# A change to a kernel

A Trainium2 kernel in Tile for eight cores. Each change is traced through the code before it is run; then its result is given, and at the end why.

## The inputs

From the reference program:

~~~python
kernel_name = 'mk_xattn_seq_d1_seqx_r4_086c36'
~~~

The reference program's inputs, by name, type and shape, before any split over the cores:

~~~text
x: bfloat16 [8, 256, 256]
ctx_1024: bfloat16 [8, 77, 256]
L0_xattn_wq: bfloat16 [256, 256]
L0_xattn_bq: bfloat16 [256]
L0_xattn_wk: bfloat16 [256, 256]
L0_xattn_bk: bfloat16 [256]
L0_xattn_wv: bfloat16 [256, 256]
L0_xattn_bv: bfloat16 [256]
L0_xattn_wo: bfloat16 [256, 256]
L0_xattn_bo: bfloat16 [256]
L0_xattn_ln1_g: bfloat16 [256]
L0_xattn_ln1_b: bfloat16 [256]
L0_xattn_ln2_g: bfloat16 [256]
L0_xattn_ln2_b: bfloat16 [256]
L0_xattn_w1: bfloat16 [256, 1024]
L0_xattn_b1: bfloat16 [1024]
L0_xattn_w2: bfloat16 [1024, 256]
L0_xattn_b2: bfloat16 [256]
~~~

## The kernel

This version passes the check below.

~~~python
import concourse.bass as bass
import concourse.tile as tile
from concourse import mybir
from concourse.kernels.custom_comms.operand import get_peer_info
from concourse.libnrt import ArmIdentity
from concourse.masks import make_identity
BF = mybir.dt.bfloat16
F32 = mybir.dt.float32
ALU = mybir.AluOpType
ACTF = mybir.ActivationFunctionType
AX = mybir.AxisListType
ET = mybir.EngineType
POOL = mybir.EngineType.Pool
NODE = 128
SK = 77
KA = 64
KB = SK - KA
RB = 8 * KB
HD = 16
E = 256
EPS = 1e-5
P = 128
WARM = 16
def input_shard_spec():
    batch = ("core_a", "core_b", "hbm")
    return {"x": (batch, None, None), "ctx_1024": (batch, None, None)}
def kernel(tc: tile.TileContext, ins: dict, outs: list) -> None:
    nc = tc.nc
    out = outs[0]
    w = {k.replace("L0_xattn_", ""): v for k, v in ins.items()}
    V, A, G, T, S = nc.vector, nc.scalar, nc.gpsimd, nc.tensor, nc.sync
    with (
        tc.sbuf_pool(name="sb", bufs=1) as sb,
        tc.psum_pool(name="ps", bufs=1) as ps,
    ):
        y = [sb.tile([P, 8, E], BF, name=f"y{h}") for h in range(2)]
        own = [y[h][:, 0, :] for h in range(2)]
        recv = [y[h][:, 1:8, :] for h in range(2)]
        x = [sb.tile([P, E], BF, name=f"x{h}") for h in range(2)]
        ctx = sb.tile([P, E], BF, name="ctx")
        wq = sb.tile([P, 2, E], BF, name="wq")
        wk = sb.tile([P, 2, E], BF, name="wk")
        wv = sb.tile([P, 2, E], BF, name="wv")
        wo = sb.tile([P, 2, E], BF, name="wo")
        w1 = sb.tile([P, 2, 4 * E], BF, name="w1")
        w2 = sb.tile([P, 8, E], BF, name="w2")
        col = {
            k: sb.tile([P, 2], BF, name=f"c_{k}") for k in ("ln1_g", "ln1_b", "bq", "bk", "bv")
        }
        b1r = sb.tile([P, 4 * E], BF, name="b1r")
        b2b = sb.tile([P, E], BF, name="b2b")
        res = sb.tile([P, P], F32, name="res")
        bor = sb.tile([P, E], BF, name="bor")
        g2b = sb.tile([P, E], BF, name="g2b")
        b2r = sb.tile([P, E], BF, name="b2r")
        ones = sb.tile([P, P], BF, name="ones")
        ident = sb.tile([P, P], BF, name="ident")
        dmy = sb.tile([P, E], BF, name="dmy")
        mask8 = sb.tile([P, 8], BF, name="mask8")
        maskB = sb.tile([P, 8], F32, name="maskB")
        maskV = sb.tile([P, 2, 16], F32, name="maskV")
        maskK = sb.tile([P, 8, KA], BF, name="maskK")
        selA = sb.tile([P, 8, KA], BF, name="selA")
        selB = sb.tile([P, 8, KB], BF, name="selB")
        vA = sb.tile([P, 16, HD + 1], BF, name="vA")
        vB = sb.tile([P, 16, HD + 1], BF, name="vB")
        def wview(a):
            return a[:, :].rearrange("(k p) n -> p k n", p=P)
        def cview(a):
            return a[:].rearrange("(m p) -> p m", p=P)
        def loadc(eng, k):
            eng.dma_start(out=col[k][:], in_=cview(w[k]))
        mneg = sb.tile([P, 4, P], BF, name="mneg")
        region = tc.manual_schedule(engines={ET.PE, ET.DVE, ET.Activation, ET.Pool, ET.SP})
        region.__enter__()
        bank = lambda b, shape, dt, name: ps.tile(shape, dt, name=name, tag=f"b{b}", bufs=1)
        S.dma_start(out=ctx[:SK], in_=w["ctx_1024"][0])
        S.dma_start(out=x[0][:], in_=w["x"][0, 0:P, :])
        S.dma_start(out=wk[:], in_=wview(w["wk"]))
        S.dma_start(out=x[1][:], in_=w["x"][0, P : 2 * P, :])
        loadc(S, "bk")
        S.dma_start(out=wq[:], in_=wview(w["wq"]))
        loadc(S, "bq")
        S.dma_start(out=wv[:], in_=wview(w["wv"]))
        A.preload_act_table_set("natural_log_exp_and_others")
        loadc(G, "ln1_g")
        loadc(G, "ln1_b")
        V.memset(dmy[:], 0.0)
        nhalf = sb.tile([P, 1], F32, name="nhalf")
        st = sb.tile([P, 5, 9], F32, name="st")
        V.memset(st[:, :, 6:8], 0.0)
        V.memset(st[:, :, 8:9], E * EPS)
        V.memset(nhalf[:], -0.5)
        V.memset(mask8[:], 1.0)
        V.memset(maskB[:], 1.0)
        V.memset(maskV[:], 0.0)
        V.memset(maskV[0:KA, 0, 0:16:2], 1.0)
        V.memset(maskV[KA:P, 0, 1:16:2], 1.0)
        V.memset(mneg[:], 0.0)
        V.memset(ones[:], 1.0)
        V.tensor_copy(b1r[:].rearrange("p (a b) -> p a b", a=4), dmy[:].unsqueeze(1).to_broadcast([P, 4, E]))
        V.tensor_copy(bor[:], dmy[:])
        V.tensor_copy(b2r[:], dmy[:])
        def band(t, n):
            G.affine_select(
                out=t[:], in_=t[:], compare_op=ALU.is_ge, fill=0.0, base=0, pattern=[[-n, 8]], channel_multiplier=1
            )
            G.affine_select(
                out=t[:], in_=t[:], compare_op=ALU.is_ge, fill=0.0, base=n - 1, pattern=[[n, 8]], channel_multiplier=-1
            )
        band(mask8, HD)
        make_identity(nc, ident[:])
        gf = sb.tile([P, 2], F32, name="gf")
        G.tensor_copy(maskK[:], mask8[:].unsqueeze(2).to_broadcast([P, 8, KA]))
        G.tensor_copy(gf[:], col["ln1_g"][:])
        G.tensor_copy(selA[:], ident[:, :8].unsqueeze(2).to_broadcast([P, 8, KA]))
        G.tensor_copy(selB[:], ident[:, :8].unsqueeze(2).to_broadcast([P, 8, KB]))
        band(maskB, KB)
        G.memset(vA[:], 0.0)
        G.tensor_copy(vA[:, :, HD], maskV[:, 0, :])
        S.dma_start(out=bor[0:1, :], in_=w["bo"][:].unsqueeze(0))
        loadc(S, "bv")
        S.dma_start(out=b1r[0:1, :], in_=w["b1"][:].unsqueeze(0))
        S.dma_start(out=wo[:], in_=wview(w["wo"]))
        S.dma_start(out=w1[:], in_=wview(w["w1"]))
        S.dma_start(out=g2b[:], in_=w["ln2_g"][:].unsqueeze(0).to_broadcast([P, E]))
        S.dma_start(out=b2r[0:1, :], in_=w["ln2_b"][:].unsqueeze(0))
        S.dma_start(out=b2b[:], in_=w["b2"][:].unsqueeze(0).to_broadcast([P, E]))
        S.dma_start(out=w2[:], in_=wview(w["w2"]))
        dps = bank(7, [P, E], F32, "dps")
        def spin(n, c):
            for _ in range(n):
                T.matmul(dps[:, :c], dmy[:, :P], dmy[:, :c], start=True, stop=True)
        spin(15, E)
        mv = sb.tile([P, 3, 2], F32, name="mv")
        lv = sb.tile([P, 3], F32, name="lv")
        rstd = sb.tile([P, 3], F32, name="rstd")
        rows = [ctx[:SK], x[0][:], x[1][:]]
        hat = [sb.tile([P, E], BF, name=f"hat{i}") for i in range(3)]
        npart = [SK, P, P]
        tT = [[sb.tile([P, npart[i]], BF, name=f"tT{i}{k}") for k in range(2)] for i in range(3)]
        def stats(i):
            V.bn_stats(st[: npart[i], i, 0:6], rows[i])
        def aggr(i):
            n = npart[i]
            V.bn_aggr(mv[:n, i, :], st[:n, i, :])
        def rsq(i):
            n = npart[i]
            A.activation(lv[:n, i : i + 1], mv[:n, i, 1:2], ACTF.Ln)
            A.activation(rstd[:n, i : i + 1], lv[:n, i : i + 1], ACTF.Exp, scale=-0.5)
        def norm(eng, i):
            n = npart[i]
            eng.tensor_scalar(
                hat[i][:n], rows[i], mv[:n, i, 0:1], rstd[:n, i : i + 1], ALU.subtract, ALU.mult
            )
        def flip(i, tp):
            n = npart[i]
            for k in range(2):
                T.transpose(tp[k], hat[i][:n, k * P : (k + 1) * P], ident[:n, :n])
        def gain(eng, i, k, tp):
            if eng is V:
                V.tensor_scalar(
                    tT[i][k][:], tp[k], col["ln1_g"][:, k : k + 1], col["ln1_b"][:, k : k + 1], ALU.mult, ALU.add
                )
            else:
                A.activation(
                    tT[i][k][:], tp[k], ACTF.Identity, scale=gf[:, k : k + 1], bias=col["ln1_b"][:, k : k + 1]
                )
        qT = [[sb.tile([P, P], BF, name=f"qT{h}{m}") for m in range(2)] for h in range(2)]
        def project_q(h, m, qps):
            for k in range(2):
                T.matmul(qps, wq[:, k, m * P : (m + 1) * P], tT[1 + h][k][:], start=k == 0, stop=k == 1)
        def evac_q(eng, h, m, qps):
            b = col["bq"][:, m : m + 1]
            if eng is V:
                V.tensor_scalar(qT[h][m][:], qps, b, None, ALU.add)
            else:
                A.activation(qT[h][m][:], qps, ACTF.Identity, bias=b)
        stats(0)
        aggr(0)
        rsq(0)
        stats(1)
        aggr(1)
        rsq(1)
        norm(V, 0)
        tp0 = [bank(k, [P, SK], BF, f"tp0{k}")[:] for k in range(2)]
        flip(0, tp0)
        spin(2, P)
        stats(2)
        norm(V, 1)
        tp1 = [bank(2 + k, [P, P], BF, f"tp1{k}")[:] for k in range(2)]
        flip(1, tp1)
        aggr(2)
        gain(V, 0, 0, tp0)
        gain(A, 0, 1, tp0)
        rsq(2)
        kps = [bank(4 + m, [P, SK], F32, f"kps{m}") for m in range(2)]
        kT = [sb.tile([P, SK], BF, name=f"kT{m}") for m in range(2)]
        kA = [sb.tile([P, 8, KA], BF, name=f"kA{m}") for m in range(2)]
        kB = [sb.tile([P, 8, KB], BF, name=f"kB{m}") for m in range(2)]
        for m in range(2):
            for k in range(2):
                T.matmul(kps[m][:], wk[:, k, m * P : (m + 1) * P], tT[0][k][:], start=k == 0, stop=k == 1)
        gain(V, 1, 0, tp1)
        gain(A, 1, 1, tp1)
        V.tensor_scalar(kT[0][:], kps[0][:], col["bk"][:, 0:1], None, ALU.add)
        A.activation(kT[1][:], kps[1][:], ACTF.Identity, bias=col["bk"][:, 1:2])
        qps0 = [bank(6, [P, P], F32, "qps00")[:], bank(0, [P, P], F32, "qps01")[:]]
        for m in range(2):
            project_q(0, m, qps0[m])
        spin(2, P)
        def spread(eng, m, half):
            hh = slice(4 * half, 4 * half + 4)
            eng.tensor_tensor(
                kA[m][:, hh, :],
                kT[m][:, :KA].unsqueeze(1).to_broadcast([P, 4, KA]),
                maskK[:, hh, :],
                ALU.mult,
            )
        def spread_b(eng, m):
            eng.tensor_tensor(
                kB[m][:],
                kT[m][:, KA:].unsqueeze(1).to_broadcast([P, 8, KB]),
                maskK[:, :, :KB],
                ALU.mult,
            )
        norm(V, 2)
        tp2 = [bank(4 + k, [P, P], BF, f"tp2{k}")[:] for k in range(2)]
        flip(2, tp2)
        spread(V, 0, 0)
        spread_b(V, 0)
        evac_q(A, 0, 0, qps0[0])
        gain(A, 2, 1, tp2)
        evac_q(A, 0, 1, qps0[1])
        spread(V, 0, 1)
        gain(V, 2, 0, tp2)
        spread_b(V, 1)
        spread(G, 1, 0)
        spread(G, 1, 1)
        mT = [[sb.tile([P, P], BF, name=f"mT{h}{m}") for m in range(2)] for h in range(2)]
        pA = [[sb.tile([P, 4, P], BF, name=f"pA{h}{m}") for m in range(2)] for h in range(2)]
        pB = [sb.tile([P, 2, P], BF, name=f"pB{h}") for h in range(2)]
        def raw(h, m, half, b):
            hh = slice(4 * half, 4 * half + 4)
            s = bank(b, [P, 4, SK], F32, f"s{h}{m}{half}")
            T.matmul(s[:, :, :KA], qT[h][m][:], kA[m][:, hh, :], start=True, stop=False, skip_group_check=True)
            T.matmul(s[:, :, KA:], qT[h][m][:], kB[m][:, hh, :], start=False, stop=True, skip_group_check=True)
            return s
        def rowmax(h, m, half, s):
            V.tensor_reduce(
                mneg[:, 2 * h + m, 4 * half : 4 * half + 4], s[:], AX.X, ALU.max, negate=True
            )
        def flip_max(eng, h, m, b):
            mtp = bank(b, [P, P], BF, f"mtp{h}{m}")
            T.transpose(mtp[:], mneg[:, 2 * h + m, :], ident[:])
            if eng is V:
                V.tensor_copy(mT[h][m][:], mtp[:])
            else:
                A.activation(mT[h][m][:], mtp[:], ACTF.Identity)
        def scores(h, m, b, ts=range(4)):
            sT = b if 0 not in ts else bank(b, [P, 4, P], F32, f"sT{h}{m}")
            for t in ts:
                T.matmul(
                    sT[:, t, :], kA[m][:, 2 * t : 2 * t + 2, :], qT[h][m][:],
                    start=t == 0, stop=False, skip_group_check=True,
                )
            return sT
        def scores_b(h, b):
            sT = bank(b, [P, 2, P], F32, f"sTb{h}")
            for m in range(2):
                T.matmul(
                    sT[:RB, m, :], kB[m][:], qT[h][m][:], start=m == 0, stop=False, skip_group_check=True
                )
            return sT
        def shift(h, m, sT):
            for t in range(4):
                T.matmul(
                    sT[:, t, :], selA[:, 2 * t : 2 * t + 2, :], mT[h][m][:],
                    start=False, stop=t == 3, skip_group_check=True,
                )
            A.activation(pA[h][m][:], sT[:], ACTF.Exp, scale=0.25)
        def shift_mm_b(h, sT, ms=range(2)):
            for m in ms:
                T.matmul(
                    sT[:RB, m, :], selB[:], mT[h][m][:], start=False, stop=m == 1, skip_group_check=True
                )
        def expo_b(h, sT):
            A.activation(pB[h][:RB], sT[:RB], ACTF.Exp, scale=0.25)
        aps = [None, None]
        accs = [None, None]
        def residual(h, b):
            acc = bank(b, [P, 4, P], F32, f"aps{h}")
            accs[h] = acc
            aps[h] = acc[:, :2, :].rearrange("p a b -> p (a b)")
            T.matmul(aps[h], ident[:], x[h][:], start=True, stop=False, skip_group_check=True)
        def residual_v(h):
            T.matmul(aps[h], ones[:], bor[:], start=False, stop=False, skip_group_check=True)
            if h == 0:
                T.matmul(
                    aps[h], col["bv"][:, 1:2].to_broadcast([P, P]), wo[:, 1, :],
                    start=False, stop=False, skip_group_check=True,
                )
        cA = sb.tile([P, 2, 2, KA], BF, name="cA")
        cB = sb.tile([P, 2, 8, KB], BF, name="cB")
        A.activation(cA[:, 0], tT[0][0][:, :KA].unsqueeze(1).to_broadcast([P, 2, KA]), ACTF.Identity)
        A.activation(cB[:, 0], tT[0][0][:, KA:].unsqueeze(1).to_broadcast([P, 8, KB]), ACTF.Identity)
        G.tensor_copy(cA[:, 1], tT[0][1][:, :KA].unsqueeze(1).to_broadcast([P, 2, KA]))
        G.tensor_copy(cB[:, 1], tT[0][1][:, KA:].unsqueeze(1).to_broadcast([P, 8, KB]))
        for m in range(2):
            G.tensor_copy(maskV[:, 1, 8 * m : 8 * m + 8], maskB[:])
        G.tensor_copy(vB[:RB, :, HD], maskV[:RB, 1, :])
        v3 = lambda a: a.rearrange("p (a b) -> p a b", a=16)
        s0 = raw(0, 0, 0, 1)
        s1 = raw(0, 0, 1, 2)
        sT00 = scores(0, 0, 3)
        rowmax(0, 0, 0, s0)
        rowmax(0, 0, 1, s1)
        qps1 = bank(4, [P, 2, P], F32, "qps1")
        for m in range(2):
            project_q(1, m, qps1[:, m, :])
        s2 = raw(0, 1, 0, 5)
        evac_q(A, 1, 0, qps1[:, 0, :])
        evac_q(A, 1, 1, qps1[:, 1, :])
        s3 = raw(0, 1, 1, 1)
        def shift_mm(h, m, sT, ts=range(4)):
            for t in ts:
                T.matmul(
                    sT[:, t, :], selA[:, 2 * t : 2 * t + 2, :], mT[h][m][:],
                    start=False, stop=t == 3, skip_group_check=True,
                )
        def expo(h, m, sT):
            A.activation(pA[h][m][:], sT[:], ACTF.Exp, scale=0.25)
        vps = [None, None]
        def project_v(i, b):
            n, c = ((P, cA), (RB, cB))[i]
            vps[i] = bank(b, [P, E], F32, f"vps{i}")
            for k in range(2):
                T.matmul(vps[i][:n], c[:, k, :, :], wv[:, k, :], start=k == 0, stop=k == 1)
        def flip_max_pe(h, m, b):
            mtp = bank(b, [P, P], BF, f"mtp{h}{m}")
            T.transpose(mtp[:], mneg[:, 2 * h + m, :], ident[:])
            return mtp
        vall = sb.tile([P, 16, HD], BF, name="vall")
        project_v(0, 7)
        flip_max(A, 0, 0, 0)
        rowmax(0, 1, 0, s2)
        rowmax(0, 1, 1, s3)
        s4 = raw(1, 0, 0, 2)
        rowmax(1, 0, 0, s4)
        A.activation(vA[0:KA, 0:16:2, :HD], v3(vps[0][0:KA])[:, 0:16:2, :], ACTF.Identity)
        A.activation(vA[KA:P, 1:16:2, :HD], v3(vps[0][KA:P])[:, 1:16:2, :], ACTF.Identity)
        sT01 = scores(0, 1, 6, range(2))
        project_v(1, 4)
        A.activation(vall[:RB], v3(vps[1][:RB]), ACTF.Identity)
        G.tensor_tensor(
            vB[:RB, :, :HD], vall[:RB], maskV[:RB, 1, :].unsqueeze(2).to_broadcast([RB, 16, HD]), ALU.mult
        )
        s5 = raw(1, 0, 1, 5)
        shift_mm(0, 0, sT00, range(2))
        flip_max(V, 0, 1, 0)
        rowmax(1, 0, 1, s5)
        shift_mm(0, 0, sT00, range(2, 4))
        expo(0, 0, sT00)
        s6 = raw(1, 1, 0, 1)
        rowmax(1, 1, 0, s6)
        scores(0, 1, sT01, range(2, 4))
        sTb0 = scores_b(0, 7)
        shift_mm(0, 1, sT01)
        expo(0, 1, sT01)
        s7 = raw(1, 1, 1, 2)
        rowmax(1, 1, 1, s7)
        shift_mm_b(0, sTb0)
        expo_b(0, sTb0)
        flip_max(V, 1, 0, 0)
        sT10 = scores(1, 0, 3)
        sT11 = scores(1, 1, 1, range(2))
        on = [sb.tile([P, 16, HD], BF, name=f"on{h}") for h in range(2)]
        oT = [sb.tile([P, 2, P], BF, name=f"oT{h}") for h in range(2)]
        rs = [sb.tile([P, 16], F32, name=f"rs{h}") for h in range(2)]
        ops = {}
        def attend_a(h, banks):
            n = 16 // len(banks)
            ops[h] = n, [bank(b, [P, n, HD + 1], F32, f"ops{h}{b}") for b in banks]
            for m in range(2):
                for t in range(4):
                    i = 8 * m + 2 * t
                    T.matmul(
                        ops[h][1][i // n][:, i % n : i % n + 2, :], pA[h][m][:, t, :], vA[:, i : i + 2, :],
                        start=i % n == 0, stop=False, skip_group_check=True,
                    )
        def attend_b(h):
            n, o = ops[h]
            for m in range(2):
                i = 8 * m
                T.matmul(
                    o[i // n][:, i % n : i % n + 8, :], pB[h][:RB, m, :], vB[:RB, i : i + 8, :],
                    start=False, stop=i % n + 8 == n, skip_group_check=True,
                )
        def attend_norm(h):
            n, o = ops[h]
            for i, part in enumerate(o):
                V.reciprocal(rs[h][:, n * i : n * i + n], part[:, :, HD])
        def attend_scale(h):
            n, o = ops[h]
            for i, part in enumerate(o):
                c = slice(n * i, n * i + n)
                V.tensor_tensor(
                    on[h][:, c], part[:, :, :HD], rs[h][:, c].unsqueeze(2).to_broadcast([P, n, HD]), ALU.mult
                )
        def evac_o(h, k, src):
            if (h, k) == (0, 1):
                V.tensor_copy(oT[h][:, k], src)
            elif k == 1:
                A.activation(oT[h][:, k], src, ACTF.Identity, bias=col["bv"][:, k : k + 1])
            else:
                V.tensor_scalar(oT[h][:, k], src, col["bv"][:, k : k + 1], None, ALU.add)
        def flip_o_half(h, k, b):
            otp = bank(b, [P, P], BF, f"otp{h}{k}")
            T.transpose(otp[:], on[h][:, 8 * k : 8 * k + 8].rearrange("p a b -> p (a b)"), ident[:])
            evac_o(h, k, otp[:])
        def project_o(h):
            for k in range(2):
                T.matmul(aps[h], oT[h][:, k, :], wo[:, k, :], start=False, stop=k == 1, skip_group_check=True)
        mv2 = sb.tile([P, 2, 2], F32, name="mv2")
        rs2 = sb.tile([P, 2], F32, name="rs2")
        xc = [sb.tile([P, E], BF, name=f"xc{h}") for h in range(2)]
        dg = [sb.tile([P, P], BF, name=f"dg{h}") for h in range(2)]
        yT = [[sb.tile([P, P], BF, name=f"yT{h}{k}") for k in range(2)] for h in range(2)]
        hT = [sb.tile([P, 8, P], BF, name=f"hT{h}") for h in range(2)]
        def ln2(h):
            V.bn_stats(st[:, 3 + h, 0:6], aps[h])
        def ln2_var(h):
            V.bn_aggr(mv2[:, h, :], st[:, 3 + h, :])
            G.tensor_tensor(rs2[:, h : h + 1], mv2[:, h, 1:2], nhalf[:], ALU.pow)
        def ln2_center(h):
            V.scalar_tensor_tensor(xc[h][:], aps[h], mv2[:, h, 0:1], g2b[:], ALU.subtract, ALU.mult)
        def ln2_diag(h):
            V.tensor_scalar(dg[h][:], ident[:], rs2[:, h : h + 1], None, ALU.mult)
        ytp = {}
        groups = {}
        slots = {}
        def ln2_bias(h, k, b):
            if h == 0:
                ytp[h, k] = groups[1, b][0][:, 3, :]
            else:
                ytp[h, k] = bank(b, [P, P], F32, f"ytp{h}{k}")[:]
            T.matmul(
                ytp[h, k], b2r[:, k * P : (k + 1) * P], ones[:], start=h == 1, stop=False, skip_group_check=True
            )
        def flip_y(h):
            for k in range(2):
                T.matmul(
                    ytp[h, k], xc[h][:, k * P : (k + 1) * P], dg[h][:],
                    start=False, stop=True, skip_group_check=True,
                )
            V.tensor_copy(yT[h][0][:], ytp[h, 0])
            A.activation(yT[h][1][:], ytp[h, 1], ACTF.Identity)
        def ffn1_bias(h, b, ms):
            if b is None:
                groups[h, b] = accs[0], ms[0] - 2
            elif (h, b) not in groups:
                groups[h, b] = bank(b, [P, 4, P], F32, f"hp{h}{b}"), ms[0]
            hp, first = groups[h, b]
            for m in ms:
                j = m - first
                slots[h, m] = hp, j
                T.matmul(
                    hp[:, j, :], b1r[:, m * P : (m + 1) * P], ones[:],
                    start=j == 0, stop=False, skip_group_check=True,
                )
        def ffn1(h, ms):
            for m in ms:
                hp, j = slots[h, m]
                for k in range(2):
                    T.matmul(
                        hp[:, j, :], w1[:, k, m * P : (m + 1) * P], yT[h][k][:],
                        start=False, stop=k == 1, skip_group_check=True,
                    )
        def gelu(h, m, n):
            hp, j = slots[h, m]
            A.activation(hT[h][:, m : m + n, :], hp[:, j : j + n, :], ACTF.Gelu)
        def ffn2(h, ms):
            for m in ms:
                T.matmul(aps[h], hT[h][:, m, :], w2[:, m, :], start=False, stop=m == 7, skip_group_check=True)
        collective = tc.collective(
            replica_groups=[list(range(8))], shared_outs=[recv[0], recv[1]], sems=8
        )
        cc = collective.__enter__()
        stores = [
            (0, range(1, 3)),
            (0, range(3, 7)),
            (0, range(7, 8)),
            (1, range(1, 2)),
            (1, range(2, 5, 2)),
            (1, range(3, 6, 2)),
            (1, range(6, 8)),
        ]
        halves = [slice(0, P), slice(P, E)]
        whole = [slice(0, E)]
        def pieces(r, h):
            return halves if h == 1 and r not in (3,) else whole
        def exchange():
            for arm in tc.SwitchCoreId([POOL, ET.SP, ET.Activation], n=NODE):
                r = arm.logical % 8
                if r == 0:
                    cc.wait_entry_barrier(synchronizes=[recv[0], recv[1]])
                    for i, (h, cores) in enumerate(stores):
                        total = 0
                        for c in cores:
                            peer = _arm_of(arm.logical + c)
                            engines = bin(get_peer_info(peer.pa, arm.pa).peer_dma_mask).count("1")
                            total += engines * len(pieces(c, h))
                        src = recv[h][:, cores[0] - 1 : cores[-1] : cores.step, :]
                        cc.wait_inc(cc.sems[i], total, acquire=[src])
                        if cores[0] == 1:
                            src, cores = y[h][:, : cores[-1] + 1], range(cores[-1] + 1)
                        b = slice(cores[0], cores[-1] + 1, cores.step)
                        (A if cores == range(2, 5, 2) else S).dma_start(out=out[b, h * P : (h + 1) * P, :].rearrange("b p e -> p b e"), in_=src)
                else:
                    to = _arm_of(arm.logical - r)
                    info = get_peer_info(arm.pa, to.pa)
                    for h, c in [(h, c) for h in range(2) for c in pieces(r, h)]:
                        (i,) = [i for i, (hh, cores) in enumerate(stores) if hh == h and r in cores]
                        cc.remote_dma(
                            recv[h][:, r - 1, c],
                            own[h][:, c],
                            remote_sem=cc.sems[i],
                            pid=info.peer_pid,
                            routing_id=info.peer_routing_id,
                            dma_engine_mask=info.peer_dma_mask,
                            local_sem=cc.sems[-1],
                        )
                    cc.wait_inc(
                        cc.sems[-1], bin(info.peer_dma_mask).count("1") * sum(len(pieces(r, h)) for h in range(2)),
                        acquire_for_writing=[own[0], own[1]], block_collective=True,
                    )
        attend_a(0, (5, 6))
        flip_max(A, 1, 1, 4)
        shift_mm(1, 0, sT10, range(1))
        attend_b(0)
        shift_mm(1, 0, sT10, range(1, 4))
        expo(1, 0, sT10)
        attend_norm(0)
        attend_scale(0)
        scores(1, 1, sT11, range(2, 4))
        shift_mm(1, 1, sT11)
        expo(1, 1, sT11)
        sTb1 = scores_b(1, 7)
        flip_o_half(0, 0, 0)
        shift_mm_b(1, sTb1)
        expo_b(1, sTb1)
        A.preload_act_table(ACTF.Gelu)
        flip_o_half(0, 1, 2)
        residual(0, 5)
        residual_v(0)
        project_o(0)
        attend_a(1, (1,))
        attend_b(1)
        ln2(0)
        attend_norm(1)
        ln2_var(0)
        attend_scale(1)
        residual(1, 7)
        residual_v(1)
        ffn1_bias(0, 3, range(4))
        ffn1_bias(1, 4, range(3))
        ffn1_bias(1, 2, range(3, 6))
        ln2_bias(0, 0, 4)
        ln2_bias(0, 1, 2)
        ln2_center(0)
        ln2_diag(0)
        flip_o_half(1, 0, 1)
        flip_o_half(1, 1, 0)
        ffn1_bias(0, 6, range(4, 8))
        ffn1_bias(1, None, range(6, 8))
        flip_y(0)
        project_o(1)
        ln2_bias(1, 0, 0)
        ffn1(0, range(4))
        gelu(0, 0, 2)
        gelu(0, 2, 2)
        ffn1(0, range(4, 8))
        gelu(0, 4, 2)
        gelu(0, 6, 2)
        ln2(1)
        ln2_var(1)
        ln2_center(1)
        ln2_diag(1)
        ln2_bias(1, 1, 1)
        ffn2(0, range(4))
        flip_y(1)
        ffn2(0, range(4, 8))
        V.tensor_tensor(own[0], aps[0], b2b[:], ALU.add)
        V.tensor_tensor(res[:], aps[1][:, :P], b2b[:, :P], ALU.add)
        for m, n in ((0, 3), (3, 3), (6, 2)):
            ffn1(1, range(m, m + n))
            gelu(1, m, n)
        fps = bank(3, [P, P], F32, "fps")
        T.matmul(aps[1][:, P:], ident[:], b2b[:, P:], start=False, stop=False, skip_group_check=True)
        def ffn2_a(ms):
            for m in ms:
                T.matmul(fps[:], hT[1][:, m, :], w2[:, m, halves[0]], start=m == 0, stop=m == 7)
        def ffn2_b(ms):
            for m in ms:
                T.matmul(
                    aps[1][:, P:], hT[1][:, m, :], w2[:, m, halves[1]],
                    start=False, stop=m == 7, skip_group_check=True,
                )
        ffn2_a(range(3))
        ffn2_b(range(3))
        ffn2_a(range(3, 6))
        ffn2_b(range(3, 4))
        ffn2_a(range(6, 8))
        ffn2_b(range(4, 8))
        V.tensor_tensor(own[1][:, halves[0]], fps[:], res[:], ALU.add)
        A.activation(own[1][:, halves[1]], aps[1][:, P:], ACTF.Identity)
        exchange()
        collective.__exit__(None, None, None)
        region.__exit__(None, None, None)
def _arm_of(logical):
    for k in range(NODE):
        a = ArmIdentity(k, n=NODE)
        if a.logical == logical:
            return a
    raise AssertionError(logical)
~~~

## The check

Each version is built for the chip and then run in the instruction-level simulator with its race detector on. The run must end, and the outputs must be finite and agree with the reference within bounds. A version can fail by a data race, a semaphore race, a deadlock, NaN or inf, wrong values, a read of memory that it has not written, or a refusal by the build. The simulator fills memory that was never written with NaN and refuses most reads of bytes that still belong to an earlier tile. Tile gives a tile its slot at its first write; tiles of one tag take their slots in the order in which the code first writes them, while other ready work may be reordered; a deadlock over slots is found when the kernel is built. The race detector takes semaphore waits and drains, with what follows from them, as order. Queue order serves between TensorE's matmuls and transposes, except in the row-tile case below; on another engine it does not order a compute instruction's write after an earlier compute instruction's read, whatever the distance. It also counts as data races, when nothing orders them, two engines on one PSUM bank and 32-partition quadrant, reads included; two matmuls from different row tiles of one tiling mode into one bank and quadrant; and two Pool instructions in which different Q7 cores both read or both write the same 16 partitions, the cores being counted from each operand's start partition. A wait on an engine's compute instruction covers its earlier compute instructions. Most reads of SBUF or PSUM bytes last written under another tensor's name are refused, padding included.

## Change 1, to the kernel above

~~~diff
--- before.py
+++ after.py
@@ -457,7 +457,7 @@
             A.activation(yT[h][1][:], ytp[h, 1], ACTF.Identity)
         def ffn1_bias(h, b, ms):
             if b is None:
-                groups[h, b] = accs[0], ms[0] - 2
+                groups[h, b] = accs[0], 4
             elif (h, b) not in groups:
                 groups[h, b] = bank(b, [P, 4, P], F32, f"hp{h}{b}"), ms[0]
             hp, first = groups[h, b]
@@ -572,9 +572,10 @@
         flip_o_half(1, 0, 1)
         flip_o_half(1, 1, 0)
         ffn1_bias(0, 6, range(4, 8))
-        ffn1_bias(1, None, range(6, 8))
+        ffn1_bias(1, None, range(6, 7))
         flip_y(0)
         project_o(1)
+        ffn1_bias(1, None, range(7, 8))
         ln2_bias(1, 0, 0)
         ffn1(0, range(4))
         gelu(0, 0, 2)
~~~

### Trace

1. Hunks, in order.
   - Hunk 1: in `ffn1_bias`, the `b is None` branch stores base 4 in `groups[h, b]` instead of `ms[0] - 2`. It touches the index `j = m - first` into `accs[0]`, the bank 5 tile `aps0` of shape [P, 4, P] F32.
   - Hunk 2a: the call after `ffn1_bias(0, 6, range(4, 8))` now covers only m=6.
   - Hunk 2b: a new call for m=7 follows `project_o(1)` and precedes `ln2_bias(1, 0, 0)`. There is no new tile, tag or semaphore; one TensorE matmul moves.

2. Index arithmetic. In the old call `ms[0]` was 6, so the base was 6 - 2 = 4, giving j=2 and j=3. In the new version m=6 gives j=2 and m=7 gives j=3, both from base 4. Would the old expression have failed on the split? For `range(7, 8)` it would give base 5 and j=2, putting both biases in one column block; the constant prevents that. The second call rewrites `groups[1, None]` with the same pair, and no other caller uses the key `(1, None)`. `slots[1, 6]` is (accs[0], 2) and `slots[1, 7]` is (accs[0], 3). Indices are unchanged.

3. Consumers of the slots. `ffn1(1, range(m, m + n))` with (6, 2) accumulates into `hp[:, 2, :]` and `hp[:, 3, :]`. `gelu(1, 6, 2)` takes j=2 from `slots[1, 6]` and reads `hp[:, 2:4, :]`. Both come well after the new call, so the Python lookup succeeds and both blocks are written on chip first. Blocks 2 and 3 span columns 256 to 511, disjoint from `aps[0]`, which is blocks 0 and 1.

4. Written bits. Does the m=7 bias overwrite, or add onto what is left in bank 5? Its `start=j == 0` is False for j=3. The Trainium skill's PSUM page says a matmul with first_mm clears the bits over the whole 2 KiB bank for the quadrants it writes. `residual(0, 5)` issues `start=True` over 128 partitions, so bits for columns 256 to 511 are clear afterwards.
   What writes bank 5 between that and the moved matmul? `residual_v(0)` and `project_o(0)` touch columns 0 to 255, and the m=6 bias touches 256 to 383. Columns 384 to 511 stay clear, so the m=7 bias overwrites and sets bits; `ffn1` then adds. No start in bank 5 falls between: `ffn1_bias(0, 6, ...)` starts bank 6, and `project_o(1)` writes bank 7 with `start=False`.

5. Bank conflict. Which other engines use bank 5 around the new position? VectorE reads `aps[0]` in `ln2(0)` and `ln2_center(0)`, both written before the m=6 bias. Tile tracks dependencies by bank within the tensor, so the m=6 matmul waits for those reads; m=7 comes later on TensorE and meets the same dependency.
   Between the two calls the other engines get only the `flip_y(0)` evacuations, which read `groups[1, 4]` and `groups[1, 2]`, banks 4 and 2. The next foreign read of bank 5 is `V.tensor_tensor(own[0], aps[0], ...)`, after `ffn2(0, ...)`, with the moved write also before it in the code. No unordered pair remains. Both writes use K=128 and M=128, so no differing row tiles arise.

6. Waiting. Can the later position close a cycle? The matmul now sits behind `flip_y(0)`, needing `xc[0]` and `dg[0]`, and `project_o(1)`, needing `oT[1]`. Those come from `ln2_center(0)`, `ln2_diag(0)` and `flip_o_half(1, ...)`, all earlier in the code. None of them reads block 3 of bank 5. No tile is first written by the moved call, so tag order on b0 through b7 is unchanged, and `ln2_bias(1, 0, 0)` still takes bank 0 after `otp11`.

7. Operands. `b1r[:, 7*P:8*P]` ends at column 1024 of a [P, 1024] tile. It was filled by the `b1r` copy, then row 0 by DMA; `ones` was memset. The output is 128 F32 columns within one bank, which TensorE may write.

8. Weighing. The riskiest access is the m=7 write into block 3 of bank 5 without start. It is closed by `residual(0, 5)` having cleared that bank's bits, and by `ln2_center(0)` preceding it under tracked bank dependencies. The sums for m=7 are the same in value and order. The forecast is a pass.

Verdict before the run: it passes the check (chance of passing: 96 in 100).

### Result

The version passed the check.

## Why change 1 passed

A near version read memory that it had not written, or went out of bounds:

~~~text
concourse.bass_interp.WorkerFailure: Worker process crashed during simulation: 1 (exit code 1), 2 (exit code 1), 3 (exit code 1), 4 (exit code 1), 5 (exit code 1), 6 (exit code 1), 7 (exit code 1), 8 (exit code 1)
Worker 1 raised RuntimeError: Attempt to read data for psum tensor aps0_461 (id: 37) accessed memory that's partially uninitialized
(The other workers' errors are in this exception's `raised`, and on stderr.)
~~~

From that version to this one:

~~~diff
--- before.py
+++ after.py
@@ -458,5 +458,5 @@
         def ffn1_bias(h, b, ms):
             if b is None:
-                groups[h, b] = accs[0], ms[0] - 2
+                groups[h, b] = accs[0], 4
             elif (h, b) not in groups:
                 groups[h, b] = bank(b, [P, 4, P], F32, f"hp{h}{b}"), ms[0]
~~~

The split call is where this could most easily break. `ffn1_bias` computes `j = m - first`, and the second call overwrites `groups[h, b]`. With `ms[0] - 2` the two calls of one block each get their own base: `range(6, 7)` gives 4 and m=6 lands in j=2, while `range(7, 8)` gives 5 and m=7 also lands in j=2. Both biases then go to columns 256 to 383 of `accs[0]`, `slots[1, 7]` names block 2, and `ffn1(1, range(6, 8))` adds both products there. Block 3 gets no matmul at all. `gelu(1, 6, 2)` takes j=2 from `slots[1, 6]` and reads `hp[:, 2:4, :]`, so half of its read was never written in that tile.

That is the near version's message: a read of psum tensor `aps0_461` that is "partially uninitialized". It names the tensor but not the reader; by elimination it is `gelu(1, 6, 2)`, since every other read of that tile goes through `aps[0]`, blocks 0 and 1, which `residual(0, 5)` had written.

The line `groups[h, b] = accs[0], 4` keeps j=2 and j=3 for any split. `residual(0, 5)`, with `start=True`, had cleared the bank's written bits, which by the PSUM skill page lets the m=7 bias overwrite without `start`.

On a chip. No chip run of this version is shown, and a pass in the simulator leaves that open.

The trace in hindsight. The forecast was right. Step 2 decided it: it worked out base 5 and j=2 for the old expression on `range(7, 8)` and named the collision that the constant prevents; the near run's uninitialized read of `aps0_461` fits that. Step 4 closed the missing `start` by the bank-wide clear of `residual(0, 5)`, and step 5 the VectorE reads of bank 5 before and after the moved matmul; the ScalarE read of that bank, `gelu(1, 6, 2)`, is in step 3. The pass settles, for the simulator, steps 5 and 6: no conflict and no deadlock arose from the later position.

To carry over. When a call that derives a base from its first index is split into several calls, work out the base for each part and compare the slots written with the span the later reader takes.
